# A change to a kernel

A Trainium2 kernel in raw Bass. Each change is traced through the code before it is run; then its result is given, and at the end why.

## The inputs

The reference program's inputs, by name, type and shape:

~~~text
x: float32 [16, 128, 256]
ctx_768: float32 [16, 128, 192]
mask_BxS_bk0: bool [16, 128]
g_xattn: float32 [1]
g_ffn: float32 [1]
L0_xattn_Wq: float32 [256, 256]
L0_xattn_Wkv: float32 [512, 192]
L0_ffn_w_router: float32 [256, 8]
L0_ffn_fc1_w: float32 [8, 256, 512]
L0_ffn_fc2_w: float32 [8, 256, 256]
L0_ffn_gate_w: float32 [256, 512]
L0_ffn_up_w: float32 [256, 512]
L0_ffn_down_w: float32 [512, 256]
~~~

## The kernel

This version passes the check below. Parts that the changes do not touch are left out, as marked.

~~~python
from contextlib import ExitStack
import numpy as np
import concourse.bass as bass
from concourse import mybir
ALU = mybir.AluOpType
ACT = mybir.ActivationFunctionType
F32 = mybir.dt.float32
F32R = mybir.dt.float32r
BF16 = mybir.dt.bfloat16
I32 = mybir.dt.int32
U32 = mybir.dt.uint32
U8 = mybir.dt.uint8
# ... lines 13 to 26 left out
class Tile:
# ... lines 28 to 34 left out
    def since(self, first):
        return not isinstance(self.i, int) or self.c >= first
def build_program(nc, x, ctx_t, mask, gates, wq, wk, wv, w_router, fc1, fc2, gate_w, up_w, down_w, out):
    T, D = x.shape
    B = T // P
    G = B // 2
# ... lines 41 to 58 left out
    with ExitStack() as es:
# ... lines 60 to 88 left out
        q_rest, k_rest = work[:, 4 * D:6 * D], work[:, 6 * D:8 * D]
        q_pc = work[:, 8 * D:11 * D].bitcast(BF16).rearrange("p (s t) -> p s t", s=3)
        k_pc = work[:, 11 * D:14 * D].bitcast(BF16).rearrange("p (s t) -> p s t", s=3)
# ... lines 92 to 99 left out
        before = sb("before", [P, P], BF16)
# ... lines 101 to 200 left out
        units = [(0, 1), (2, 3), (4, 5), (6,), (7,)]
        ended = {unit[-1]: u for u, unit in enumerate(units)}
# ... lines 203 to 234 left out
        S = {n: sem(n) for n in names}
# ... lines 236 to 246 left out
        k_ok, q_ok = [S["k1_ok"], S["k2_ok"], S["k3_ok"]], [S["q1_ok"], S["q2_ok"], S["q3_ok"]]
        kr_ok, qr_ok, nm_ok = S["kr_ok"], S["qr_ok"], S["nm_ok"]
        g0_done, u0_done, sig_taken, hid0_ok = S["g0_done"], S["u0_done"], S["sig_read"], S["hid0_ok"]
        ctx_in, qst, kst, rows_in, scat = two("ctx_in"), two("qst"), two("kst"), two("rows_in"), two("scat")
# ... lines 251 to 279 left out
        def live(g):
            return 0 <= g < G
# ... lines 282 to 292 left out
        def copied(taken, g):
            return 96 + 48 * (g // 2) if taken is kst else 96 * (g // 2 + 1)
        @block.sync
        def _(sp):
# ... lines 297 to 307 left out
            def stack_k(g, piece):
                sp.wait_ge(k_ok[piece], g + 1)
                for p, row in K_ROWS:
                    if p == piece and not (g >= 2 and p == 0):
                        sp.dma_start(k_st[row:PIECES * HD:PIECES, g % 2].rearrange("p h t -> p (h t)"),
                                     k_pc[:, p, :]).then_inc(kst[g % 2], 16)
            def stack_q(g, piece):
                sp.wait_ge(q_ok[piece], g + 1)
                for p, row in Q_ROWS:
                    if p == piece:
                        sp.dma_start(q_st[row:PIECES * HD:PIECES, g % 2].rearrange("p h t -> p (h t)"),
                                     q_pc[:, p, :]).then_inc(qst[g % 2], 16)
# ... lines 320 to 358 left out
            pads = nc.values_load_multi_w_load_instructions(
                pad_i[0:1, :], engines=[mybir.EngineType.SP], min_val=0, max_val=NULL_ROW - P)[1]
            for e in range(E):
                sp.dma_start(xs[bass.ds(pads[e], P), :], zrow[:, :]).then_inc(pad_out, 16)
            sp.wait_ge(table_ok, 1)
            first = nc.values_load_multi_w_load_instructions(
                base_i[0:1, 0:HEAD], engines=[mybir.EngineType.SP], min_val=0, max_val=NULL_ROW,
                    skip_runtime_bounds_check_because=CLAMPED)[1]
            sp.wait_ge(scat[0], ALL_0)
            sp.wait_ge(scat[1], ALL_1)
            sp.wait_ge(pad_out, 16 * E)
            def first_rows(i, c, n):
                at = base_i[0:1, c:c + n] if isinstance(i, int) else base_i[0:1, bass.ds(i * TURN + c, n)]
                return nc.values_load_multi_w_load_instructions(
                    at, engines=[mybir.EngineType.SP], min_val=0, max_val=NULL_ROW,
                    skip_runtime_bounds_check_because=CLAMPED)[1]
            def load_tile(t, row):
                r = t.c % 4
                if t.since(4):
                    sp.wait_ge(xst_done, t.n(-3))
                    sp.wait_ge(dst_ok, t.n(-3))
                sp.dma_start(xs_in[:, r, :], xs[bass.ds(row, P), :]).then_inc(tile_in[r], 16)
            expert_steps(sp, load_tile, lambda i, c, n: first if c == 0 else first_rows(i, c, n))
            for r in range(4):
                sp.wait_ge(ysc[r], 16 * len(range(r, NT, 4)))
            for c in range(NCH):
                sp.dma_start(y_in[c], y_view[:, CH * c:CH * c + CH]).then_inc(y_got[c], 16)
            for c in range(NCH - 1):
                sp.wait_ge(y_added, c + 1)
                sp.wait_ge(base_ok, CH * (c + 1))
                sp.dma_start(out_view[:, CH * c:CH * c + CH, :], x_all[:, CH * c:CH * c + CH, :]).then_inc(out_done, 16)
            for t in range(0, CH, 2):
                sp.wait_ge(base_ok, B - CH + t + 1)
                sp.dma_start(out_view[:, B - CH + t, :], x_all[:, B - CH + t, :]).then_inc(out_done, 16)
            sp.wait_ge(out_done, 16 * (NCH - 1 + CH))
        @block.gpsimd
        def _(pool):
            nc.gpsimd.memset(wr_s[:, :, :], 0.0).then_inc(wr_ok, 1)
            nc.gpsimd.memset(ident[:, :], 0.0).then_inc(pool_link, 1)
            nc.gpsimd.memset(ident_b[:, :], 0.0).then_inc(pool_link, 1)
            nc.gpsimd.memset(before[:, :], 1.0).then_inc(pool_link, 1)
            nc.gpsimd.memset(tri_f[:, :, :], 1.0).then_inc(pool_link, 1)
            nc.gpsimd.memset(mhalf[:, :], -0.5).then_inc(pool_link, 1)
            pool.wait_ge(pool_link, 5)
            nc.gpsimd.affine_select(out=ident[:, :], in_=ident[:, :], compare_op=ALU.not_equal, fill=1.0,
                                    base=0, pattern=[[-1, P]], channel_multiplier=1).then_inc(const_ok, 1)
            nc.gpsimd.affine_select(out=ident_b[:, :], in_=ident_b[:, :], compare_op=ALU.not_equal, fill=1.0,
                                    base=0, pattern=[[-1, P]], channel_multiplier=1).then_inc(const_ok, 1)
            nc.gpsimd.affine_select(out=before[:, :], in_=before[:, :], compare_op=ALU.is_gt, fill=0.0,
                                    base=0, pattern=[[1, P]], channel_multiplier=-1).then_inc(const_ok, 1)
            nc.gpsimd.affine_select(out=tri_f[:, :, :], in_=tri_f[:, :, :], compare_op=ALU.is_ge, fill=0.0,
                                    base=0, pattern=[[1, 8], [-1, 8]], channel_multiplier=0).then_inc(const_ok, 1)
            nc.gpsimd.iota(e_i[:, :], pattern=[[1, 8]], base=0, channel_multiplier=0).then_inc(const_ok, 1)
            nc.gpsimd.iota(t_i[:, :], pattern=[[1, NT]], base=0, channel_multiplier=0).then_inc(const_ok, 1)
            nc.gpsimd.iota(bits[:, :], pattern=[[0, NW], [3, 8]], base=0, channel_multiplier=0).then_inc(const_ok, 1)
            nc.gpsimd.memset(eid_i[:, NT:8 * NW], 0).then_inc(const_ok, 1)
            nc.gpsimd.iota(dest_i[:, :], pattern=[[-4, 2], [-2, 2], [-1, 2]], base=2 * T,
                           channel_multiplier=-2 * B).then_inc(const_ok, 1)
            nc.gpsimd.memset(zrow[:, :], 0.0).then_inc(zero_row_ok, 1)
            pool.wait_ge(zero_row_ok, 1)
            nc.gpsimd.dma_start(xs[NULL_ROW:NULL_ROW + P, :], zrow[:, :]).then_inc(scat[1], 16)
            def power1(b0, b1, count):
                pool.wait_ge(ln1_var, count)
                nc.gpsimd.tensor_tensor(rs1[:, b0:b1], ve1[:, b0:b1], mhalf[:, b0:b1], ALU.pow).then_inc(rs1_ok, 1)
            def power2(g, j):
# ... lines 424 to 440 stand in the diff
                    for h in range(2):
                        pool.wait_ge(st_done[j][h], g - 1)
                for p, row in K_ROWS:
                    if p == 0:
                        nc.gpsimd.dma_start(k_st[row:PIECES * HD:PIECES, g % 2].rearrange("p h t -> p (h t)"),
                                            k_pc[:, p, :]).then_inc(khi[g % 2], 16)
            power1(0, 2, 1)
            power1(2, 4, 2)
# ... lines 449 to 476 stand in the diff
                r = t.c % 4
                tiles = held(pool, t.n(1))
                pool.wait_ge(pool_link, 5)
                pool.wait_ge(y_ok, tiles)
                pool.wait_ge(dst_ok, tiles)
                nc.gpsimd.indirect_dma_start(
                    ys, bass.IndirectOffsetOnAxis(dst_u[:, r:r + 1], 0), y_out[:, r, :], None,
                    bounds_check=2 * T - 1, oob_is_err=False).then_inc(ysc[r], 16)
                if isinstance(t.i, int) and t.c in (1, 3):
                    c = 2 + t.c // 2
                    tokens = slice(CH * P * c, CH * P * (c + 1))
                    pool.wait_ge(high_ok, c + 2)
                    low_half(xt_lo[:, :, tokens], xt_all[:, :, tokens], xt_hi[:, 2 * c - 4:2 * c - 2, :])
            for n, (low, w, high) in enumerate(((gate_lo, gate_s, gate_hi), (up_lo, up_s, up_hi),
                                                (down_lo, down_s, down_hi))):
                pool.wait_ge(gu_done, NJ)
                pool.wait_ge(f2lo_ok, E)
                if n == 2:
                    pool.wait_ge(down_done, 2 * CH)
                pool.wait_ge(high_ok, n + 1)
                low_half(low[:, :, :], w[:, :, :], high[:, :, :])
            expert_steps(pool, scatter)
        @block.scalar
        def _(sa):
            sa.dma_start(wk_s[:, :, :, :], wk).then_inc(wk_in, 16)
            sa.dma_start(wq_s[:, :, :, :], wq).then_inc(wq_in, 16)
            def load_experts(e):
                sa.dma_start(fc1_s[:, 2 * e:2 * e + 2, :], fc1[:, 2 * e:2 * e + 2, :]).then_inc(fc1_in, 16)
                sa.dma_start(fc2_s[:, 2 * e:2 * e + 2, :], fc2[:, 2 * e:2 * e + 2, :]).then_inc(fc2_in, 16)
            def norm1(g):
                sa.wait_ge(nm_ok, min(g + 1, 3))
                if g:
                    sa.wait_ge(xnt_done, g)
                for j in range(2):
                    b = 2 * g + j
                    nc.scalar.activation(xn[:, j, :], x_all[:, b, :], ACT.Identity, bias=nm1[:, b:b + 1],
                                         scale=rm1[:, b:b + 1]).then_inc(xn_ok, 1)
            def first(g, done, taken, out, ready, whole=ps_kq):
                sa.wait_ge(done, g + 1)
                if g:
                    sa.wait_ge(taken[(g - 1) % 2], copied(taken, g - 1))
                if taken is kst and g >= 3:
                    sa.wait_ge(khi[(g - 1) % 2], 48 * ((g - 1) // 2))
                nc.scalar.activation(out[:, 0, :], whole, ACT.Copy).then_inc(ready, 1)
            def second(g, rest_ok, rest, out, ready):
                sa.wait_ge(rest_ok, g + 1)
                nc.scalar.activation(out[:, 1, :], rest, ACT.Copy).then_inc(ready, 1)
            def normed_t(g):
                sa.wait_ge(xnt_done, g + 1)
                if g:
                    sa.wait_ge(q_done, g)
                nc.scalar.activation(xn_t[:, :, :], ps_v.rearrange("p (k t) -> p k t", k=2),
                                     ACT.Copy).then_inc(xnt_ok, 1)
            def values_in(g):
                sa.wait_ge(v_done, g + 1)
                if g == 0:
                    sa.wait_ge(v_ones_ok, 1)
                    sa.wait_ge(tanh_ok, 1)
                if g >= 2:
                    sa.wait_ge(pv_done[0][1], g - 1)
                    sa.wait_ge(pv_done[1][1], g - 1)
                dst = v_s[:, g % 2].rearrange("p j (h e) -> p j h e", e=VW)[:, :, :, 0:HD]
                nc.scalar.activation(dst, ps_v.rearrange("p (j h e) -> p j h e", j=2, h=HEADS), ACT.Copy,
                                     scale=tg[:, 0:1]).then_inc(v_ok, 1)
            def max_t(g, j):
# ... lines 542 to 548 left out
                    sa.wait_ge(pv_done[j][h], g)
                nc.scalar.activation(probs[:, 2 * j + h], ps_t, ACT.Exp, scale=HD ** -0.5
                                     ).then_inc(probs_ok[j][h], 1)
            def heads_out(g, j):
                sa.wait_ge(pv_done[j][1], g + 1)
                if j:
                    sa.wait_ge(ot_done[0], g + 1)
                elif g:
                    sa.wait_ge(ot_done[1], g)
                nc.scalar.activation(ot_s[:, :], ps_o, ACT.Copy).then_inc(ot_ok[j], 1)
            def second_row(g, j):
                sa.wait_ge(xn2_ok[j], g + 1)
                nc.scalar.activation(rows_of[g][:, 2 * j + 1, 0:D], rows_of[g][:, 2 * j, 0:D],
                                     ACT.Copy).then_inc(dup_ok[j], 1)
            def tokens_t(g):
                sa.wait_ge(x2t_done, g + 1)
                nc.scalar.activation(xt_all[:, :, TG * g:TG * g + TG], ps_x, ACT.Copy).then_inc(xt_ok, 1)
            def second_score(g):
                if g not in ended:
                    return
                n = 2 * len(units[ended[g]])
                sa.wait_ge(dif_ok, ended[g] + 1)
                nc.scalar.activation(ex[:, 0:n, :], dif[:, 0:n, :], ACT.Exp).then_inc(ex_ok, 1)
            def high_of_fc1(e):
                sa.wait_ge(fc1_in, 16 * E)
                nc.scalar.activation(fc1_hi[:, 2 * e:2 * e + 2, :], fc1_s[:, 2 * e:2 * e + 2, :],
                                     ACT.Copy).then_inc(fhi_ok, 1)
            def tanh_0(j):
                sa.wait_ge(g0_done, j + 1)
                if j:
                    sa.wait_ge(hid0_ok, j)
                else:
                    sa.wait_ge(s_done[0][0], G)
                nc.scalar.activation(sig_a[:, :], ps[:, BANKS_0[0], :], ACT.Tanh, scale=0.5).then_inc(sig_ok, 1)
            sa.wait_ge(gates_done, 1)
            nc.scalar.activation(tg[:, :], ps_c[:, 0:2], ACT.Tanh).then_inc(tanh_ok, 1)
            norm1(0)
            normed_t(0)
            norm1(1)
            first(0, k_done, kst, k_pc, k_ok[0])
            second(0, kr_ok, k_rest, k_pc, k_ok[1])
            first(0, q_done, qst, q_pc, q_ok[0], ps_q0)
            second(0, qr_ok, q_rest, q_pc, q_ok[1])
            sa.wait_ge(q_ok[0], 1)
            for p, row in Q_ROWS:
                if p == 0:
                    sa.dma_start(q_st[row:PIECES * HD:PIECES, 0].rearrange("p h t -> p (h t)"),
                                 q_pc[:, p, :]).then_inc(qst[0], 16)
            values_in(0)
            normed_t(1)
            for s in range(2, G + 2):
                if live(s - 4):
                    exp(s - 4, 1, 1)
                if live(s - 5):
                    tokens_t(s - 5)
                if live(s - 2) and s > 2:
                    first(s - 2, q_done, qst, q_pc, q_ok[0])
                if live(s - 3):
                    max_t(s - 3, 0)
                if live(s - 2) and s > 2:
                    values_in(s - 2)
                    second(s - 2, qr_ok, q_rest, q_pc, q_ok[1])
                if live(s - 5):
                    second_row(s - 5, 0)
                if live(s - 1) and s > 2:
# ... lines 614 to 625 stand in the diff
                if s == G + 1:
                    tanh_0(0)
                if live(s - 1):
                    second(s - 1, kr_ok, k_rest, k_pc, k_ok[1])
                if live(s - 3):
                    heads_out(s - 3, 0)
                    exp(s - 3, 1, 0)
                if live(s - 5):
                    second_score(s - 5)
                    second_row(s - 5, 1)
                if live(s - 2):
                    load_experts(s - 2)
                if s in (2, 3, 4):
                    to, of = ((gate_s, gate_w), (up_s, up_w), (down_s, down_w))[s - 2]
                    sa.dma_start(to[:, :, :], of).then_inc(ffn_in, 16)
            def high_of_fc2(e):
                sa.wait_ge(fc2_in, 16 * E)
                nc.scalar.activation(fc2_hi[:, 2 * e:2 * e + 2, :], fc2_s[:, 2 * e:2 * e + 2, :],
                                     ACT.Copy).then_inc(f2hi_ok, 1)
            def gate_silu(c, j, bank):
                sa.wait_ge(gu_done, (c - 1) * NJ + j + 1)
                if c == 1 and j < 2:
                    sa.wait_ge(scat[1], ALL_1)
                else:
                    sa.wait_ge(hid_ok, (c - 1) * NJ + j - 1)
                nc.scalar.activation(sil_sh[:, j % 2], ps[:, bank, :], ACT.Silu).then_inc(sil_ok, 1)
            def high_half(out, w):
                nc.scalar.activation(out, w, ACT.Copy).then_inc(high_ok, 1)
            g = G - 1
            exp(g - 1, 1, 1)
            tokens_t(g - 2)
            max_t(g, 0)
            second_row(g - 2, 0)
            heads_out(g - 1, 1)
            tanh_0(1)
            max_t(g, 1)
            exp(g, 0, 0)
            second_row(g - 2, 1)
            exp(g, 0, 1)
            second_score(g - 2)
            heads_out(g, 0)
            tanh_0(2)
            exp(g, 1, 0)
            tokens_t(g - 1)
            exp(g, 1, 1)
            heads_out(g, 1)
            second_row(g - 1, 0)
            second_row(g - 1, 1)
            high_of_fc1(0)
            high_of_fc1(1)
            tanh_0(3)
            second_score(g - 1)
            tokens_t(g)
            second_row(g, 0)
            second_row(g, 1)
            high_of_fc1(2)
            second_score(g)
            gate_silu(1, 0, BANKS_1[0][0])
            for e in range(3, 6):
                high_of_fc1(e)
            gate_silu(1, 1, BANKS_1[1][0])
            for e in range(6, E):
                high_of_fc1(e)
            for e in range(E):
                high_of_fc2(e)
            sa.wait_ge(scat[0], ALL_0)
# ... lines 692 to 722 left out
                if t.c + 1 < NT:
                    expert_silu(t, 1)
                if t.since(1):
                    expert_y(t, -1)
                if isinstance(t.i, int) and t.c in (0, 2):
                    c = 2 + t.c // 2
                    high_half(xt_hi[:, 2 * c - 4:2 * c - 2, :], xt_all[:, :, CH * P * c:CH * P * (c + 1)])
            rows_in_halves(Tile(0, 0), 0)
            rows_in_halves(Tile(0, 0), 1)
            expert_silu(Tile(0, 0), 0)
            expert_steps(sa, step)
            gate_silu(2, 0, 1)
            expert_y(Tile(0, NT), -1)
            for c in range(2, NCH):
                for j in range(NJ):
                    if (c, j) != (2, 0):
                        gate_silu(c, j, (j + 1) % 2)
                    sa.wait_ge(prod_ok, (c - 2) * NJ + j + 1)
                    if j == 0:
                        sa.wait_ge(down_done, c * CH)
                    nc.scalar.activation(hid_hi[:, j, :], sil_sh[:, j % 2], ACT.Copy).then_inc(hhi_ok, 1)
            for t in range(1, CH, 2):
                sa.wait_ge(base_ok, B - CH + t + 1)
                sa.dma_start(out_view[:, B - CH + t, :], x_all[:, B - CH + t, :]).then_inc(out_done, 16)
        @block.vector
        def _(ve):
            links = [0]
            def link(ins):
                links[0] += 1
                ins.then_inc(dve_link, 1)
                ve.wait_ge(dve_link, links[0])
            def relink():
                if links[0]:
                    ve.wait_ge(dve_link, links[0])
                    ve.sem_clear(dve_link)
                    links[0] = 0
            nc.vector.memset(ones_r[:, :], 1.0).then_inc(const_ok, 1)
            nc.vector.memset(ones_b[:, :], 1.0).then_inc(const_ok, 1)
            nc.vector.memset(cum[:, :], 0.0).then_inc(cum_ok, 1)
            def stats(b0, b1):
                for b in range(b0, b1):
                    nc.vector.bn_stats(st1[:, b, :], x_all[:, b, :]).then_inc(dve_link, 1)
                links[0] += b1 - b0
                ve.wait_ge(dve_link, links[0])
                for b in range(b0, b1):
                    nc.vector.bn_aggr(mv1[:, b, :], st1[:, b, :]).then_inc(dve_link, 1)
                links[0] += b1 - b0
                ve.wait_ge(dve_link, links[0])
                nc.vector.tensor_scalar(ve1[:, b0:b1], mv1[:, b0:b1, 1], EPS, None, ALU.add).then_inc(ln1_var, 1)
            def first_norm(b0, b1, count):
                ve.wait_ge(rs1_ok, count)
                link(nc.vector.tensor_tensor(rm1[:, b0:b1], rs1[:, b0:b1], mask_f[:, b0:b1], ALU.mult))
                nc.vector.scalar_tensor_tensor(nm1[:, b0:b1], mv1[:, b0:b1, 0], -1.0, rm1[:, b0:b1],
                                               ALU.mult, ALU.mult).then_inc(nm_ok, 1)
            def gated_0(j):
                ve.wait_ge(sig_ok, j + 1)
                nc.vector.scalar_tensor_tensor(sig_a[:, :], sig_a[:, :], 1.0, ps[:, BANKS_0[0], :], ALU.add, ALU.mult
                                               ).then_inc(sig_taken, 1)
            def times_0(j):
                ve.wait_ge(sig_taken, j + 1)
                ve.wait_ge(u0_done, j + 1)
                nc.vector.scalar_tensor_tensor(hid_a[:, j, :], sig_a[:, :], 0.5, ps[:, BANKS_0[1], :],
                                               ALU.mult, ALU.mult).then_inc(hid0_ok, 1)
            def rest(g, whole, high, low, last, out, ready):
                ve.wait_ge(high, g + 1)
# ... lines 788 to 798 stand in the diff
                    ve.wait_ge(pieces_ok[j], g)
                nc.vector.reduce_max(mx[:, j, 8 * h:8 * h + 8], ps_s, AX_X).then_inc(max_ok[j][h], 1)
            def pieces(g, j):
                ve.wait_ge(max_ok[j][0], g + 1)
                ve.wait_ge(max_ok[j][1], g + 1)
                if g:
                    ve.wait_ge(maxt_done[j], g)
                link(nc.vector.tensor_scalar(mx_pc[:, j, 0, :], mx[:, j, :], -1.0, None, ALU.mult))
                link(nc.vector.scalar_tensor_tensor(mx_rest[:, :], mx[:, j, :], -1.0, mx_pc[:, j, 0, :],
                                                    ALU.mult, ALU.subtract))
                link(nc.vector.tensor_copy(mx_pc[:, j, 1, :], mx_rest[:, :]))
                nc.vector.tensor_tensor(mx_pc[:, j, 2, :], mx_rest[:, :], mx_pc[:, j, 1, :],
                                        ALU.subtract).then_inc(pieces_ok[j], 1)
            atts = [att[:, :], att_1[:, :]]
            def attended(g, j):
                ve.wait_ge(ot_done[j], g + 1)
                o = ps_o.rearrange("p (h e) -> p h e", e=VW)
                link(nc.vector.reciprocal(rsum[:, :], o[:, :, HD]))
                nc.vector.tensor_tensor(atts[j].rearrange("p (h e) -> p h e", e=HD), o[:, :, 0:HD],
                                        rsum[:, :].unsqueeze(2).broadcast_to([P, HEADS, HD]),
                                        ALU.mult).then_inc(o_read[j], 1)
            def residual(g, j):
                ve.wait_ge(o_read[j], g + 1)
                xb = x_all[:, 2 * g + j, :]
                link(nc.vector.tensor_tensor(xb, xb, atts[j], ALU.add))
                link(nc.vector.bn_stats(st2[:, :], xb))
                link(nc.vector.bn_aggr(mv2[:, g % 2, j, :], st2[:, :]))
                nc.vector.tensor_scalar(ve2[:, g % 2, j:j + 1], mv2[:, g % 2, j, 1:2], EPS, None, ALU.add
                                        ).then_inc(ln2_var[j], 1)
            def norm2(g, j):
                ve.wait_ge(rs2_ok[j], g + 1)
                if g == G - 2:
                    ve.wait_ge(v_done, G)
                    ve.wait_ge(q_ok[2], G)
                elif 4 <= g < G - 2:
                    ve.wait_ge(scat[0], 64 * 2)
                nc.vector.tensor_scalar(rows_of[g][:, 2 * j, 0:D], x_all[:, 2 * g + j, :], mv2[:, g % 2, j, 0:1],
                                        rs2[:, g % 2, j:j + 1], ALU.subtract, ALU.mult).then_inc(xn2_ok[j], 1)
            def logits(g):
                at = g - units[g // 2 if g < 6 else g - 3][0]
                ve.wait_ge(router_done, g + 1)
                nc.vector.tensor_copy(lg[:, 2 * at:2 * at + 2, :],
                                      ps_c[:, 0:2 * NV].rearrange("p (j e) -> p j e", j=2)[:, :, 0:8]
                                      ).then_inc(lg_read, 1)
            def choice(g):
                if g not in ended:
                    return
                n = 2 * len(units[ended[g]])
                ve.wait_ge(lg_read, g + 1)
                for j in range(n):
                    nc.vector.max(top[:, j, :], lg[:, j, :]).then_inc(dve_link, 1)
                links[0] += n
                ve.wait_ge(dve_link, links[0])
                nc.vector.tensor_tensor(dif[:, 0:n, :], top[:, 0:n, 1:2], top[:, 0:n, 0:1], ALU.subtract
                                        ).then_inc(dif_ok, 1)
            def chosen(g):
                if g not in ended:
                    return
                n = 2 * len(units[ended[g]])
                for j in range(n):
                    nc.vector.max_index(topi[:, j, :], top[:, j, :], lg[:, j, :]).then_inc(dve_link, 1)
                links[0] += n
                ve.wait_ge(dve_link, links[0])
                link(nc.vector.tensor_copy(idx_f[:, 0:2 * n].rearrange("p (j k) -> p j k", k=2), topi[:, 0:n, 0:2]))
                link(nc.vector.tensor_tensor(oh[:, 0:n, :, :].rearrange("p j k e -> p (j k) e"),
                                             e_f[:, :].unsqueeze(1).broadcast_to([P, 2 * n, 8]),
                                             idx_f[:, 0:2 * n].unsqueeze(2).broadcast_to([P, 2 * n, 8]), ALU.is_equal))
                nc.vector.tensor_tensor(cnt[:, 0:n, :], oh[:, 0:n, 0, :], oh[:, 0:n, 1, :], ALU.add).then_inc(oh_ok, 1)
            def places(g):
                if g not in ended:
                    return
                u, n = ended[g], 2 * len(units[ended[g]])
                ve.wait_ge(pos_done, u + 1)
                nc.vector.tensor_tensor(slot[:, 0:n, :], ps_c[:, 192:192 + 8 * n].rearrange("p (j e) -> p j e", j=n),
                                        er_f[:, :].unsqueeze(1).broadcast_to([P, n, 8]), ALU.add
                                        ).then_inc(pos_read, 1)
                ve.wait_ge(pos_read, u + 1)
                link(nc.vector.tensor_tensor(slot_p[:, 0:n, :, :], oh[:, 0:n, :, :],
                                             slot[:, 0:n, :].unsqueeze(2).broadcast_to([P, n, 2, 8]), ALU.mult))
                link(nc.vector.reduce_sum(slot_f[:, 0:2 * n],
                                          slot_p[:, 0:n, :, :].rearrange("p j k e -> p (j k) e"), AX_X))
                nc.vector.tensor_copy(slot_u[:, units[u][0]:g + 1, :].rearrange("p g m -> p (g m)"), slot_f[:, 0:2 * n]
                                      ).then_inc(slots_ok, 1)
                if g < G - 1:
                    link(nc.vector.reduce_sum(new[:, :], cnt[:, 0:n, :].rearrange("p j e -> p e j"), AX_X))
                    nc.vector.tensor_tensor(cum[:, :], cum[:, :], new[:, :], ALU.add).then_inc(cum_ok, 1)
            def weights(g):
                if g not in ended:
                    return
                u, n = ended[g], 2 * len(units[ended[g]])
                ve.wait_ge(ex_ok, u + 1)
                link(nc.vector.tensor_scalar(den[:, 0:n, :], ex[:, 0:n, :], 1.0, None, ALU.add))
                link(nc.vector.reciprocal(sc1[:, 0:n, :], den[:, 0:n, :]))
                rows = rows_in_unit[u].rearrange("p (j k) c -> p j k c", k=2)
                link(nc.vector.tensor_scalar(rows[:, :, 0, D + 1:D + 2], sc1[:, 0:n, :], tg[:, 1:2], None, ALU.mult))
                nc.vector.tensor_tensor(rows[:, :, 1, D + 1:D + 2], rows[:, :, 0, D + 1:D + 2], ex[:, 0:n, :],
                                        ALU.mult).then_inc(dve_link, 1)
                links[0] += 1
                half = 4 * (u == len(units) - 1)
                nc.vector.tensor_copy(rows_in_unit[u][:, :, D], dest_f[:, half:half + 2 * n]).then_inc(w_ok, 1)
                ve.wait_ge(w_ok, u + 1)
                if n == 4:
                    link(nc.vector.tensor_scalar(dest_f[:, :], dest_f[:, :], -8.0, None, ALU.add))
            link(nc.vector.memset(v_s[:, :, :, :], 0.0))
            ones = v_s[:, :, :, :].rearrange("p a j (h e) -> p (a j h) e", e=VW)[:, :, HD:HD + 1]
            nc.vector.memset(ones, 1.0).then_inc(v_ones_ok, 1)
            ve.wait_ge(x_in0, 16)
            stats(0, 2)
            ve.wait_ge(small_in, 32)
            link(nc.vector.tensor_copy(mask_f[:, :], mask_u[:, :].bitcast(U8)))
            first_norm(0, 2, 1)
            ve.wait_ge(x_in1, 16)
            stats(2, 4)
# ... lines 912 to 919 stand in the diff
            first_norm(4, B, 3)
            ve.wait_ge(const_ok, 11)
            nc.vector.tensor_copy(e_f[:, :], e_i[:, :]).then_inc(dve_link, 1)
            nc.vector.tensor_copy(t_f[:, :], t_i[:, :]).then_inc(dve_link, 1)
            links[0] += 2
            link(nc.vector.tensor_copy(dest_f[:, :], dest_i[:, :]))
            link(nc.vector.tensor_scalar(er_f[:, :], e_f[:, :], float(R), None, ALU.mult))
            relink()
            for s in range(2, G + 2):
                if live(s - 2):
                    maxima(s - 2, 0, 0)
                if live(s - 5):
                    places(s - 5)
# ... lines 933 to 940 stand in the diff
                if live(s - 2):
                    maxima(s - 2, 0, 1)
                if live(s - 3):
                    attended(s - 3, 0)
                if live(s - 2):
                    pieces(s - 2, 0)
                if live(s - 3):
                    residual(s - 3, 0)
                if live(s - 2):
# ... lines 950 to 955 stand in the diff
                    maxima(s - 2, 1, 1)
                if live(s - 4):
# ... lines 958 to 967 stand in the diff
                    choice(s - 4)
                    chosen(s - 4)
                if live(s - 3):
                    attended(s - 3, 1)
                if live(s - 3):
                    residual(s - 3, 1)
                if live(s):
                    rest(s, ps_kq, k_ok[0], k_pc, k_ok[2], k_rest, kr_ok)
                relink()
            def sum_and_add(c, at, banks):
                for t in range(CH):
                    ve.wait_ge(down_done, c * CH + t + 1 if c >= 1 else (t | 1) + 1)
                    xb = x_all[:, at + t, :] if isinstance(at, int) else x_all[:, bass.ds(at + t, 1), :].rearrange(
                        "p a d -> p (a d)")
                    nc.vector.scalar_tensor_tensor(xb, banks[t], tg[:, 1:2], xb, ALU.mult, ALU.add
                                                   ).then_inc(base_ok, 1)
            def times(c, j):
                ve.wait_ge(sil_ok, j + 1)
                nc.vector.tensor_tensor(hid_1[:, j, :], ps[:, BANKS_1[j % 2][1], :], sil_sh[:, j % 2], ALU.mult
                                        ).then_inc(hid_ok, 1)
            def low_of_fc1(e):
                ve.wait_ge(fhi_ok, e + 1)
                nc.vector.tensor_tensor(fc1_lo[:, 2 * e:2 * e + 2, :], fc1_s[:, 2 * e:2 * e + 2, :],
                                        fc1_hi[:, 2 * e:2 * e + 2, :].bitcast(F32), ALU.subtract).then_inc(flo_ok, 1)
            def low_of_fc2(e):
                ve.wait_ge(f2hi_ok, e + 1)
                nc.vector.tensor_tensor(fc2_lo[:, 2 * e:2 * e + 2, :], fc2_s[:, 2 * e:2 * e + 2, :],
                                        fc2_hi[:, 2 * e:2 * e + 2, :].bitcast(F32), ALU.subtract).then_inc(f2lo_ok, 1)
            def table():
                ve.wait_ge(pos_done, len(units))
                link(nc.vector.tensor_copy(c_f[:, :], ps_c[0:1, 224:232]))
                nc.vector.tensor_tensor(pad_f[:, :], er_f[0:1, :], c_f[:, :], ALU.add).then_inc(dve_link, 1)
                links[0] += 1
                link(nc.vector.tensor_scalar(c_up[:, :], c_f[:, :], float(P - 1), None, ALU.add))
                nc.vector.tensor_copy(pad_i[:, :], pad_f[:, :]).then_inc(pads_ok, 1)
                link(nc.vector.tensor_scalar(c_sh[:, :], c_up[:, :], 7, None, ALU.logical_shift_right))
                link(nc.vector.tensor_copy(nt_f[:, :], c_sh[:, :]))
                link(nc.vector.tensor_tensor(end_m[:, :, :], tri_f[:, :, :],
                                             nt_f[:, :].unsqueeze(1).broadcast_to([1, 8, 8]), ALU.mult))
                link(nc.vector.reduce_sum(end_f[:, :], end_m[:, :, :], AX_X))
                nc.vector.tensor_scalar(jump[:, :], nt_f[:, :], float(-P), float(R), ALU.mult, ALU.add
                                        ).then_inc(dve_link, 1)
                links[0] += 1
                link(nc.vector.tensor_tensor(past[:, :, :], t_f[:, :].unsqueeze(2).broadcast_to([1, NT, 8]),
                                             end_f[:, :].unsqueeze(1).broadcast_to([1, NT, 8]), ALU.is_ge))
                nc.vector.tensor_tensor(past_j[:, :, :], past[:, :, :],
                                        jump[:, :].unsqueeze(1).broadcast_to([1, NT, 8]), ALU.mult
                                        ).then_inc(dve_link, 1)
                links[0] += 1
                link(nc.vector.reduce_sum(eid_f[:, :], past[:, :, :], AX_X))
                link(nc.vector.reduce_sum(base_f[:, :], past_j[:, :, :], AX_X))
                link(nc.vector.scalar_tensor_tensor(base_f[:, :], t_f[:, :], float(P), base_f[:, :], ALU.mult, ALU.add))
                nc.vector.tensor_scalar(base_i[:, :], base_f[:, :], float(NULL_ROW), None, ALU.min).then_inc(table_ok, 1)
                link(nc.vector.tensor_scalar(eid_i[:, 0:NT], eid_f[:, :], float(E - 1), None, ALU.min))
                link(nc.vector.tensor_tensor(eid_s[:, :], eid_i[:, :], bits[:, :], ALU.logical_shift_left))
                link(nc.vector.reduce_sum(word_f[:, :], eid_s[:, :].rearrange("o (w r) -> o w r", r=8), AX_X))
                nc.vector.tensor_copy(eid_w[:, :], word_f[:, :]).then_inc(words_ok, 1)
            g = G - 1
            norm2(g - 1, 0)
            norm2(g - 1, 1)
            places(g - 2)
            weights(g - 2)
            attended(g, 0)
            gated_0(2)
            times_0(2)
# ... lines 1033 to 1041 left out
            weights(g - 1)
# ... lines 1043 to 1048 left out
            weights(g)
# ... lines 1050 to 1065 left out
            def expert_rows(t, d):
# ... lines 1067 to 1070 left out
                nc.vector.tensor_tensor(xs_lo[:, par],
                                        ps[:, par, 0:2 * P].rearrange("p (k t) -> p k t", k=2),
                                        xs_hi[:, par].bitcast(F32), ALU.subtract).then_inc(xlo_ok, 1)
# ... lines 1074 to 1088 left out
            def expert_actt(t):
# ... lines 1090 to 1096 left out
                nc.vector.tensor_tensor(act_lo[:, par], whole, act_hi[:, par].bitcast(F32),
                                        ALU.subtract).then_inc(actt_ok, 1)
# ... lines 1099 to 1115 left out
            def low_of_hidden(c, j):
                ve.wait_ge(hhi_ok, (c - 2) * NJ + j + 1)
                nc.vector.tensor_tensor(hid_lo[:, j, :], sil_sh[:, j % 2], hid_hi[:, j, :].bitcast(F32),
                                        ALU.subtract).then_inc(hid_ok, 1)
# ... lines 1120 to 1153 left out
        def _(pe):
# ... lines 1155 to 1204 left out
            def scores(g, j, h):
                if (j, h) == (0, 0):
                    pe.wait_ge(qst[g % 2], 96 * (g // 2 + 1))
                    pe.wait_ge(kst[g % 2], copied(kst, g))
# ... lines 1209 to 1271 left out
            def tokens_t(g):
# ... lines 1273 to 1277 left out
                if g >= 2:
                    pe.wait_ge(pos_read, g // 2 if g < G - 1 else len(units) - 1)
# ... lines 1280 to 1295 left out
            def positions(g):
                if g not in ended:
                    return
                u, n = ended[g], 2 * len(units[ended[g]])
# ... lines 1300 to 1488 left out
            def products(out, high, low, x_high, x_low, first, last):
                for n, (a, b) in enumerate(((high, x_high), (high, x_low), (low, x_high))):
                    ins = nc.tensor.matmul(out, a, b, start=first and n == 0, stop=last and n == 2)
# ... lines 1492 to 1614 left out
~~~

## The check

Each version is built for the chip and then run in the instruction-level simulator with its race detector on. The run must end, and the outputs must be finite and agree with the reference within bounds. A version can fail by a data race, a semaphore race, a deadlock, NaN or inf, wrong values, a read of memory that it has not written, or a refusal by the build. The simulator fills memory that was never written with NaN and refuses most reads of bytes that still belong to an earlier tile.

## Change 1, to the kernel above

~~~diff
--- before.py
+++ after.py
@@ -424,17 +424,26 @@
                 pool.wait_ge(ln2_var[j], g + 1)
                 nc.gpsimd.tensor_tensor(rs2[:, g % 2, j:j + 1], ve2[:, g % 2, j:j + 1], mhalf[:, 0:1],
                                         ALU.pow).then_inc(rs2_ok[j], 1)
-            def dispatch(g, first, last):
+            def dispatch(g):
                 u = g // 2 if g < 6 else g - 3
-                if g == units[u][0] and first == 0:
+                if g == units[u][0]:
                     pool.wait_ge(slots_ok, u + 1)
                     pool.wait_ge(w_ok, u + 1)
                     pool.wait_ge(dup_ok[0], units[u][-1] + 1)
                     pool.wait_ge(dup_ok[1], units[u][-1] + 1)
-                for m in range(first, last):
+                for m in range(4):
+                    if (g, m) == (G - 4, 1):
+                        power2(G - 1, 0)
+                    if (g, m) == (G - 3, 0):
+                        power2(G - 1, 1)
                     nc.gpsimd.indirect_dma_start(
                         xs, bass.IndirectOffsetOnAxis(slot_u[:, g, m:m + 1], 0), rows_of[g][:, m, :], None,
                         bounds_check=NULL_ROW + P - 1, oob_is_err=False).then_inc(scat[u == 1], 16)
+            def third(g, taken, rest, second, out, ready):
+                pool.wait_ge(second, g + 1)
+                if g:
+                    pool.wait_ge(taken[(g - 1) % 2], copied(taken, g - 1))
+                nc.gpsimd.tensor_tensor(out[:, 2, :], rest, out[:, 1, :], ALU.subtract).then_inc(ready, 1)
             def stack_k_high(g):
                 pool.wait_ge(k_ok[0], g + 1)
                 for j in range(2):
@@ -449,28 +458,26 @@
             pool.wait_ge(rs1_ok, 2)
             nc.gpsimd.memset(k_f[PIECES * HD:PIECES * HD + 3, :], TWO_ONES).then_inc(kones_ok, 1)
             pool.wait_ge(kones_ok, 1)
+            third(0, kst, k_rest, k_ok[1], k_pc, k_ok[2])
+            third(0, qst, q_rest, q_ok[1], q_pc, q_ok[2])
             power1(4, B, 3)
+            third(1, kst, k_rest, k_ok[1], k_pc, k_ok[2])
+            third(1, qst, q_rest, q_ok[1], q_pc, q_ok[2])
             for s in range(2, G + 2):
-                early = 2 if s % 2 else 1
                 if live(s - 3):
                     power2(s - 3, 0)
                 if live(s - 6):
-                    dispatch(s - 6, 0, early)
+                    dispatch(s - 6)
                 if live(s - 3):
                     power2(s - 3, 1)
-                if live(s - 6):
-                    dispatch(s - 6, early, 2 * early)
                 if live(s):
+                    third(s, kst, k_rest, k_ok[1], k_pc, k_ok[2])
                     stack_k_high(s)
-                if live(s - 6):
-                    dispatch(s - 6, 2 * early, 4)
-            dispatch(G - 4, 0, 1)
-            power2(G - 1, 0)
-            dispatch(G - 4, 1, 4)
-            power2(G - 1, 1)
-            dispatch(G - 3, 0, 4)
-            dispatch(G - 2, 0, 4)
-            dispatch(G - 1, 0, 4)
+                    third(s, qst, q_rest, q_ok[1], q_pc, q_ok[2])
+            dispatch(G - 4)
+            dispatch(G - 3)
+            dispatch(G - 2)
+            dispatch(G - 1)
             def low_half(low, w, high):
                 nc.gpsimd.tensor_tensor(low, w, high.bitcast(F32), ALU.subtract).then_inc(low_ok, 1)
             def scatter(t):
@@ -614,12 +621,14 @@
                     normed_t(s - 1)
                 if live(s - 4):
                     heads_out(s - 4, 1)
+                if live(s) and s > 2:
+                    norm1(s)
                 if live(s - 3):
                     exp(s - 3, 0, 0)
                     max_t(s - 3, 1)
                 if live(s - 1):
                     first(s - 1, k_done, kst, k_pc, k_ok[0])
-                if live(s):
+                if s == 2:
                     norm1(s)
                 if live(s - 3):
                     exp(s - 3, 0, 1)
@@ -788,11 +797,6 @@
                 if g:
                     ve.wait_ge(last, g)
                 nc.vector.tensor_tensor(out, whole, low[:, 0, :], ALU.subtract).then_inc(ready, 1)
-            def third(g, taken, rest, second, out, ready):
-                ve.wait_ge(second, g + 1)
-                if g:
-                    ve.wait_ge(taken[(g - 1) % 2], copied(taken, g - 1))
-                nc.vector.tensor_tensor(out[:, 2, :], rest, out[:, 1, :], ALU.subtract).then_inc(ready, 1)
             def maxima(g, j, h):
                 ve.wait_ge(s_done[j][h], g + 1)
                 if g:
@@ -912,8 +916,6 @@
             first_norm(2, 4, 2)
             rest(0, ps_kq, k_ok[0], k_pc, k_ok[2], k_rest, kr_ok)
             rest(0, ps_q0, q_ok[0], q_pc, q_ok[2], q_rest, qr_ok)
-            third(0, kst, k_rest, k_ok[1], k_pc, k_ok[2])
-            third(0, qst, q_rest, q_ok[1], q_pc, q_ok[2])
             ve.wait_ge(x_rest, 16)
             stats(4, B)
             rest(1, ps_kq, k_ok[0], k_pc, k_ok[2], k_rest, kr_ok)
@@ -933,8 +935,6 @@
                 if live(s - 4):
                     norm2(s - 4, 0)
                     norm2(s - 4, 1)
-                if live(s - 1):
-                    third(s - 1, kst, k_rest, k_ok[1], k_pc, k_ok[2])
                 if s == G + 1:
                     gated_0(0)
                     times_0(0)
@@ -950,6 +950,8 @@
                     maxima(s - 2, 1, 0)
                 if live(s - 1):
                     rest(s - 1, ps_kq, q_ok[0], q_pc, q_ok[2], q_rest, qr_ok)
+                if live(s - 5):
+                    weights(s - 5)
                 if s == G + 1:
                     gated_0(1)
                 if live(s - 2):
@@ -958,10 +960,6 @@
                     logits(s - 4)
                 if live(s - 2):
                     pieces(s - 2, 1)
-                if live(s - 1):
-                    third(s - 1, qst, q_rest, q_ok[1], q_pc, q_ok[2])
-                if live(s - 5):
-                    weights(s - 5)
                 if s == G + 1:
                     times_0(1)
                 if live(s - 4):
~~~

### Trace

1. Hunks in order.
 - Pool `dispatch(g)`: loses its `first, last` range and issues all four scatters of a group. `power2(G - 1, 0)` and `power2(G - 1, 1)` are now called inside it. Touches `slot_u`, `rows_of`, `scat`, `rs2`.
 - Pool gains `third`: reads `rest` and `out[:, 1, :]`, writes `out[:, 2, :]`, increments `k_ok[2]` or `q_ok[2]`.
 - Pool prologue and loop: `third(0)`, `third(1)`, then for live s `third(s)` for k, `stack_k_high(s)`, `third(s)` for q. The tail is four `dispatch` calls.
 - Scalar: `norm1(s)` moves earlier for s > 2 and stays put for s == 2. Touches `xn`, `xn_ok`.
 - Vector: `third` and all its calls go. `weights(s - 5)` moves ahead of `maxima(s - 2, 1, 1)`.

2. Legality of the moved subtraction. `k_rest` and `q_rest` are slices of `work`; `k_pc` and `q_pc` are bitcasts of `work` to BF16. `work` is a DMA source through `k_pc`, so it is in SBUF, not PSUM. The Trainium skill (GPSIMD Engine Reference) bars PSUM from this engine, and no operand is in PSUM. This two-input elementwise subtraction there is slower but valid. The formula is unchanged.

3. Who orders the inputs? `third` waits `second` (`k_ok[1]`) for g + 1. Scalar's `second` waits `rest_ok` for g + 1 before it reads `rest`, so `k_ok[1]` = g + 1 implies `rest(g)` and `second(g)` finished. Both inputs are covered across engines.

4. Is the buffer reused too early, now that Vector no longer does the reading? `rest(g)` does `ve.wait_ge(last, g)` with `last` = `k_ok[2]` or `q_ok[2]`, so `rest(g)` writes only after `third(g - 1)` completed on Pool. `second(g)` overwrites piece 1 only after `rest(g)`, hence after `third(g - 1)` too. The cross-engine WAR is held by a real semaphore.

5. Write of piece 2 against the stacking DMAs. For g = 1 the wait is `kst[0]` >= `copied(kst, 0)` = 96. For g = 3 it is `kst[0]` >= 96 + 48 = 144: six copies for group 0, three non-high copies for group 2. High-piece copies go to `khi`, and they read piece 0, which `third` does not write. For q, g = 3: `qst[0]` >= 192. Group 4's copies cannot add to these counts early: every group-4 piece is made after `first(3)`. The full counts mean the data was read.

6. Start-up deadlock? Pool meets `third(0)` twice before `power1(4, B, 3)`. Scalar's `first(0)` and `second(0)` for k and q come after `norm1(1)`, which, beyond the `xnt_done` 1 that `normed_t(0)` has already waited for, needs only `nm_ok` 2, from `first_norm(2, 4, 2)` and `power1(2, 4, 2)`; Pool has issued that. Vector's two `rest(0)` calls precede `stats(4, B)`. So both `third(0)` finish without `rs1_ok` 3, and then `power1(4, B, 3)` meets `ln1_var` 3.

7. Does s = 2 close a ring? Vector runs `rest(1)` for k before `first_norm(4, B, 3)`, and it needs `k_ok[0]` 2, from Scalar's `first(1)`. `norm1(2)` needs `nm_ok` 3, from that `first_norm`. The special case `if s == 2` keeps `norm1(2)` behind `first(1)`, so there is no ring. `rest(1)` also needs `k_ok[2]` 1, given in step 6.

8. Pool then waits in `third(1)` for q on `q_ok[1]` 2, made by Scalar at s = 3 after `first(1)` for q, `max_t(0, 0)` and `values_in(1)`. Vector at s = 2 has done `pieces(0, 0)` before its `rest(1)` for q, so it is reached. Pool's `third(2)` for k needs Scalar's `second(2)` at s = 3. Before it stand `norm1(3)` (`xnt_done` 3, which `normed_t(2)` had already waited for), `max_t(0, 1)` (Vector `pieces(0, 1)` at s = 2) and `first(2)` (`kst[1]` 96, given by `third(1)`). All are supplied.

9. Middle trip, s = g. Pool reaches `power2(g - 3, 0)` only after `third(g - 1)` for q, which needs Scalar's `second(g - 1)` at s = g + 1. That needs Vector's `rest(g - 1)` for q at s = g. The consumer of `power2(g - 3)` is `norm2(g - 3)`, in Vector's s = g + 1. The supply is one trip ahead. At s = 4: `power2(1, *)` feeds `norm2(1)` at Vector s = 5, while `third(3)` for q needs only Vector s = 4.

10. `stack_k_high(g)` now sits behind `third(g)` for k. Scalar's `first(g + 1)` for k at s = g + 2 needs `khi`; `third(g)` needs `second(g)`, made at Scalar s = g + 1, earlier. Its `st_done` >= g - 1 concerns group g - 2, whose `exp(g - 2, 1, 0)` is in Scalar s = g + 1. `third(g)` for q needs Scalar s = g + 2 anyway. The issue order of the tensor engine and of SP is left out in part; the Pool order k(g), q(g), k(g + 1) equals Vector's former order, so a queue served in that order still gets its pieces.

11. Dispatch, G = 8 (units end at 7). s = 6 gives `dispatch(0)`: needs `slots_ok` 1, `w_ok` 1, `dup_ok` 2. `places(1)` and `weights(1)` are in Vector s = 6, `second_row(1, 1)` in Scalar s = 6; `third(6)` for k follows and needs Scalar s = 7. The last trip s = 9 does `dispatch(3)`, then `power2(6, 1)`. In the tail `(4, 1)` calls `power2(7, 0)` and `(5, 0)` calls `power2(7, 1)`: the old tail order exactly. Neither pair occurs in the loop, whose last group is 3.

12. Moved `weights(s - 5)`: it waits `ex_ok` u + 1 from `second_score(1)` at Scalar s = 6. Could Vector, now stopped before `maxima(4, 1, 1)`, block Scalar? `rest(5)` for q just ahead already waits for Scalar's `first(5)` at s = 7, which is past `second_score(1)`. At s = 8, `rest(7)` for q waits on Scalar s = 9 likewise. At s = 9, group 4 is not in `ended`, so it returns. Its buffers `den`, `sc1`, `dest_f` are not used by the crossed `maxima`, `logits` or `pieces`; the `link` counter follows program order and `relink` still waits before clearing.

13. `norm1(s)` earlier for s > 2: it overwrites `xn`, guarded by `xnt_done` >= s, which means the transposes of group s - 1 have read it. `normed_t(s - 1)` waits for the same count, so no added blocking.

14. Aliases of `work` later on. `norm2(6)` waits `q_ok[2]` 8. Pool issued `third(7)` for k before that for q. Each Q7 core finishes its share in order, and completion needs all eight, so `q_ok[2]` 8 also covers the k read. `tanh_0(0)` waits `s_done[0][0]` 8, and `scores(7, 0, 0)` waited for the full `qst` and `kst`, which need both `third(7)`. The layouts of `sig_a`, `hid_a` and `rows_of` are left out.

15. Consecutive Pool instructions reading across cores: the warning concerns partitions written by a different core. `third` works lane by lane, and no new Pool instruction reads what the preceding one wrote. `power2` does not touch `work`.

16. Weighing: no fault is established. The riskiest new access is Pool's read of `k_rest` and `q_rest` against Vector's next `rest`; it is closed by `ve.wait_ge(last, g)`. The longest new wait chain, `third` for q ahead of `power2` and `dispatch`, stays acyclic in the printed lines; some uncertainty remains in the tensor engine order left out. The forecast is a pass.

Verdict before the run: it passes the check (chance of passing: 87 in 100).

### Result

The version passed the check. It also gave the right result on a Trainium2 chip.

## Why change 1 passed

A near version deadlocked:

~~~text
DeadlockException: Deadlock detected!
simulate(): machine quiescent with 21 timeline(s) still parked — deadlock:
  Core 0: DVE waits for ACT, ACT waits for DVE.
  The program has branches, so an instruction said to be still to come may never run.
  Core 0: DVE is stuck at I-1797 (EventSemaphore, just before kernel.py:797): k1_ok (Sem130) is 1 and must be >= 2. ACT I-1056 (Activation, kernel.py:527) would add 1, but comes 4 instructions after I-1051, where ACT is stuck; 6 more instructions would add to it.
  Core 0: ACT is stuck at I-1051 (EventSemaphore, just before kernel.py:519): nm_ok (Sem122) is 2
~~~

From that version to this one:

~~~diff
--- before.py
+++ after.py
@@ -622,5 +622,5 @@
                 if live(s - 4):
                     heads_out(s - 4, 1)
-                if live(s):
+                if live(s) and s > 2:
                     norm1(s)
                 if live(s - 3):
@@ -629,4 +629,6 @@
                 if live(s - 1):
                     first(s - 1, k_done, kst, k_pc, k_ok[0])
+                if s == 2:
+                    norm1(s)
                 if live(s - 3):
                     exp(s - 3, 0, 1)
~~~

The easiest place to break was Scalar's trip s = 2. `norm1(2)` does `sa.wait_ge(nm_ok, min(g + 1, 3))`, so it needs 3. The third increment comes from Vector's `first_norm(4, B, 3)`, which stands after `rest(1, ps_kq, k_ok[0], ...)`. That `rest` waits for `k_ok[0]` (`k1_ok`) 2, supplied by Scalar's `first(1, k_done, kst, k_pc, k_ok[0])`.

In the passing version `if s == 2:` leaves `norm1(s)` after that `first`, so Scalar supplies `k1_ok` 2 before it waits for `nm_ok` 3. For s > 2 the early call is harmless: `nm_ok` never needs more than 3, already met at s = 2, and `normed_t(s - 1)`, earlier in the same trip, has waited for the same `xnt_done` count s.

The near version has the early call under plain `if live(s):`. Its message shows the ring: DVE needs `k1_ok` >= 2 and finds 1; ACT, at I-1051, finds `nm_ok` at 2; I-1056, which would add to `k1_ok`, comes 4 instructions after it. The deciding rule, from the code and the message, is that each engine issues its stream in order, so a wait blocks the increment behind it.

The moved `third` keeps its ordering through `pool.wait_ge(second, g + 1)` and `ve.wait_ge(last, g)`.

The trace in hindsight. Step 7 decided it: it named the exact ring that the near version's message reports, with `nm_ok` 3 against `k_ok[0]` 2. Steps 3 and 4 close the moved subtraction, and step 13 closes the early `norm1` for later trips. Recounted and right: `copied` gives 96, 144 and 192; `scat[0]` reaches 64 * 2 = 128; `ended` holds groups 1, 3, 5, 6 and 7.



Step 10 rests partly on left-out tensor engine and SP order, step 5 on the left-out `K_ROWS`, and step 14 on left-out layouts of `sig_a`, `hid_a` and `rows_of`. The simulator pass settles those doubts for the simulator; for the chip, the reported right result shows only that this run was correct.

To carry over. When a call with a semaphore wait is moved earlier in one engine's unrolled loop, test the first trip separately: check whether the awaited increment sits, on the other engine, behind a wait that only an instruction now after the moved call can meet.
